# Ordering of the output-projection tail on the vector engine: the `o_ready` hand-over of split context batches between Pool, DVE, PE and SP

A Trainium2 kernel in raw Bass, reviewed for correctness before it was run.

## The reference

~~~python
import numpy as np
import jax
import jax.numpy as jnp
def _softmax(x, axis=-1):
    return jax.nn.softmax(x, axis=axis)
def _gelu(x):
    return jax.nn.gelu(x, approximate=True)
def _silu(x):
    return jax.nn.silu(x)
def _sigmoid(x):
    return jax.nn.sigmoid(x)
def _layernorm(x, axis=-1, eps=1e-05):
    m = jnp.mean(x, axis=axis, keepdims=True)
    v = jnp.var(x, axis=axis, keepdims=True)
    return (x - m) / jnp.sqrt(v + eps)
def _scatter_add(tgt, idx, src, axis=0):
    return tgt.at[idx].add(src)
def _segment_sum(src, seg, n):
    return jax.ops.segment_sum(src, seg, n)
kernel_name = 'mk_xattn_seq_d1_seqx_r4_582dd6'
def setup_inputs(seed: int=0):
    np.random.seed(seed)
    _w = jnp.asarray
    def _rec_inputs():
        import jax
        import jax.numpy as jnp
        _rk = jax.random.key(seed)
        x = -0.0003929 + 0.9999 * jax.random.normal(jax.random.fold_in(_rk, 1), (8, 256, 1024), jnp.float32)
        _lenS = 256 - jax.random.randint(jax.random.fold_in(_rk, 7), (8,), 0, max(1, 256 // 4) + 1, jnp.int32)
        _lenS2 = 256 - jax.random.randint(jax.random.fold_in(_rk, 8), (8,), 0, max(1, 256 // 4) + 1, jnp.int32)
        _ctx_4096P = jax.random.normal(jax.random.fold_in(_rk, 11), (8, 16, 1024), jnp.float32)
        _ctx_4096c = jax.random.dirichlet(jax.random.fold_in(_rk, 511), 0.3 * jnp.ones((16,), jnp.float32), (8, 256))
        _ctx_4096t = jnp.einsum('bsk,bkd->bsd', _ctx_4096c, _ctx_4096P)
        _ctx_4096t = _ctx_4096t * jax.lax.rsqrt(jnp.mean(jnp.square(_ctx_4096t)) + 1e-12) * 0.953939
        ctx_4096 = 2.81802e-05 + 1.00001 * (_ctx_4096t + 0.3 * jax.random.normal(jax.random.fold_in(_rk, 611), (8, 256, 1024), jnp.float32))
        return (x, ctx_4096)
    x, ctx_4096 = _rec_inputs()
    def _L0_xattn_setup():
        import jax, jax.numpy as jnp
        import numpy as np
        H = 1024
        NH = 32
        NKV = 8
        HD = H // NH
        R = 16
        SCALING = 32.0 / 16.0
        def _lora_linear(x, W, A, B):
            return x @ W + SCALING * (x @ A @ B)
        key = jax.random.key(seed)
        ks = jax.random.split(key, 16)
        d = {'hidden_states': jax.random.normal(ks[0], (4, 256, H), jnp.float32), 'traces': jax.random.normal(ks[1], (4, 256, H), jnp.float32), 'Wq': jax.random.normal(ks[2], (H, H), jnp.float32) * 0.02, 'Aq': jax.random.normal(ks[3], (H, R), jnp.float32) * 0.02, 'Bq': jax.random.normal(ks[4], (R, H), jnp.float32) * 0.02, 'Wk': jax.random.normal(ks[5], (H, NKV * HD), jnp.float32) * 0.02, 'Ak': jax.random.normal(ks[6], (H, R), jnp.float32) * 0.02, 'Bk': jax.random.normal(ks[7], (R, NKV * HD), jnp.float32) * 0.02, 'Wv': jax.random.normal(ks[8], (H, NKV * HD), jnp.float32) * 0.02, 'Av': jax.random.normal(ks[9], (H, R), jnp.float32) * 0.02, 'Bv': jax.random.normal(ks[10], (R, NKV * HD), jnp.float32) * 0.02, 'Wo': jax.random.normal(ks[11], (H, H), jnp.float32) * 0.02, 'Ao': jax.random.normal(ks[12], (H, R), jnp.float32) * 0.02, 'Bo': jax.random.normal(ks[13], (R, H), jnp.float32) * 0.02}
        return d
    _L0_xattn_all = _L0_xattn_setup()
    _L0_xattn_in = {k: v for k, v in _L0_xattn_all.items() if k in ('Wq', 'Aq', 'Bq', 'Wk', 'Ak', 'Bk', 'Wv', 'Av', 'Bv', 'Wo', 'Ao', 'Bo')}
    del _L0_xattn_all
    return {'x': x, 'ctx_4096': ctx_4096, 'L0_xattn_Wq': _L0_xattn_in['Wq'], 'L0_xattn_Aq': _L0_xattn_in['Aq'], 'L0_xattn_Bq': _L0_xattn_in['Bq'], 'L0_xattn_Wk': _L0_xattn_in['Wk'], 'L0_xattn_Ak': _L0_xattn_in['Ak'], 'L0_xattn_Bk': _L0_xattn_in['Bk'], 'L0_xattn_Wv': _L0_xattn_in['Wv'], 'L0_xattn_Av': _L0_xattn_in['Av'], 'L0_xattn_Bv': _L0_xattn_in['Bv'], 'L0_xattn_Wo': _L0_xattn_in['Wo'], 'L0_xattn_Ao': _L0_xattn_in['Ao'], 'L0_xattn_Bo': _L0_xattn_in['Bo']}
def reference(x, ctx_4096, L0_xattn_Wq, L0_xattn_Aq, L0_xattn_Bq, L0_xattn_Wk, L0_xattn_Ak, L0_xattn_Bk, L0_xattn_Wv, L0_xattn_Av, L0_xattn_Bv, L0_xattn_Wo, L0_xattn_Ao, L0_xattn_Bo):
    import jax
    import jax.numpy as jnp
    def _L0_xattn_ref(hidden_states, traces, Wq, Aq, Bq, Wk, Ak, Bk, Wv, Av, Bv, Wo, Ao, Bo):
        import jax, jax.numpy as jnp
        import numpy as np
        H = 1024
        NH = 32
        NKV = 8
        HD = H // NH
        R = 16
        SCALING = 32.0 / 16.0
        def _lora_linear(x, W, A, B):
            return x @ W + SCALING * (x @ A @ B)
        bsz, q_len, _ = hidden_states.shape
        t_len = traces.shape[1]
        groups = NH // NKV
        q = _lora_linear(hidden_states, Wq, Aq, Bq).reshape(bsz, q_len, NH, HD)
        q = jnp.transpose(q, (0, 2, 1, 3))
        k = _lora_linear(traces, Wk, Ak, Bk).reshape(bsz, t_len, NKV, HD)
        v = _lora_linear(traces, Wv, Av, Bv).reshape(bsz, t_len, NKV, HD)
        k = jnp.transpose(k, (0, 2, 1, 3))
        v = jnp.transpose(v, (0, 2, 1, 3))
        k = jnp.repeat(k, groups, axis=1)
        v = jnp.repeat(v, groups, axis=1)
        scores = jnp.einsum('bhqd,bhtd->bhqt', q, k) / jnp.sqrt(jnp.asarray(HD, q.dtype))
        attn = jax.nn.softmax(scores, axis=-1)
        context = jnp.einsum('bhqt,bhtd->bhqd', attn, v)
        context = jnp.transpose(context, (0, 2, 1, 3)).reshape(bsz, q_len, H)
        out = _lora_linear(context, Wo, Ao, Bo)
        return hidden_states + out
    x = _L0_xattn_ref(x, ctx_4096, L0_xattn_Wq, L0_xattn_Aq, L0_xattn_Bq, L0_xattn_Wk, L0_xattn_Ak, L0_xattn_Bk, L0_xattn_Wv, L0_xattn_Av, L0_xattn_Bv, L0_xattn_Wo, L0_xattn_Ao, L0_xattn_Bo)
    return x
_drawn_inputs = setup_inputs
def setup_inputs(seed=0):
    import zlib
    import numpy as np
    out = dict(_drawn_inputs(seed))
    spreads = {}
    factors = {'L0_xattn_Aq': 8.0, 'L0_xattn_Bq': 8.0, 'L0_xattn_Ak': 8.0, 'L0_xattn_Bk': 8.0}
    for name, (base, spread) in spreads.items():
        noise = np.random.default_rng([zlib.crc32(name.encode()), seed]).standard_normal(out[name].shape)
        drawn = base * np.exp(spread * noise) if base else spread * noise
        out[name] = jnp.asarray(drawn.astype(out[name].dtype))
    for name, factor in factors.items():
        out[name] = (out[name] * factor).astype(out[name].dtype)
    return out
~~~

## The kernel before

This version failed with a semaphore race:

~~~text
SemaphoreRace: DVE (I-3343) increments semaphore 176:o_ready from 1 to 2 and is not ordered after PE (I-5749)'s wait for it >= 1, which can be met by Pool (I-1459) (incremented it to 1) and also by this update: on hardware the wait may pass after either.
~~~

Parts that the change does not touch are left out, as marked.

~~~python
from contextlib import ExitStack
import concourse.bass as bass
from concourse import mybir
P = 128
NB = 8
S = 256
D = 1024
KT = D // P
HD = 32
NG = 8
GH = 4
KV = NG * HD
R = 4
LORA_SCALE = 2.0
SCORE_SCALE = float(HD) ** -0.5
SLOTS = 4 * NG
AHEAD = 4
RING = 4
M_ROWS = 8
KM = 3 * HD + M_ROWS
FIRST = 3
GROUP_MM = 3 * KT
FILL = 9
DMA = 16
F32 = mybir.dt.float32
F32R = mybir.dt.float32r
ALU = mybir.AluOpType
ACT = mybir.ActivationFunctionType
AXIS = mybir.AxisListType.X
PROLOGUE = [("k", 0, 0), ("k", 1, 0), ("v", 0, 0), ("q", 0, 0), ("q", 1, 0), ("q", 2, 0),
            ("q", 3, 0), ("v", 1, 0)]
PRO_Q = 3
BODY = [("q", 4, 0), ("q", 5, 0), ("q", 6, 0), ("q", 7, 0), ("k", 0, 1), ("k", 1, 1),
        ("q", 0, 1), ("q", 1, 1), ("q", 2, 1), ("q", 3, 1), ("v", 0, 1), ("v", 1, 1)]
LAST = [g for g in BODY if g[2] == 0]
PRO = len(PROLOGUE)
PER = len(BODY)
SPLITS_PER = sum(g[0] != "v" for g in BODY)
SPLITS_PRO = sum(g[0] != "v" for g in PROLOGUE)
assert PER * GROUP_MM == SLOTS * FILL
FOLD_KV, FOLD_Q, FOLD_O = 0, KT, 3 * KT
FOLDS = 5 * KT
WARM_UP = 48
FOLD_SLOTS = (8, 9, 12, 13) + tuple(range(16, 28))
LAST_FILL = 6
OUT_SLOT, OUT_FILL = 20, 6
EARLY, EARLY_FILL = 6, 7
W_RING = 6
def xattn(nc, xt, ct, xn, wq, wkv, wo, a4, b4kv, b4q, b4o, out):
    with ExitStack() as ctx:
        def sb(name, shape, dt):
            return ctx.enter_context(nc.sbuf_tensor(name, shape, dt))
        def sem(name):
            return ctx.enter_context(nc.semaphore(name))
# ... lines 55 to 93 left out
        banks = ctx.enter_context(nc.psum_tensor("banks", [P, 8, 512], F32))
# ... lines 95 to 99 left out
        q_dram = nc.dram_tensor("q_parts", [4, 2, P, S], F32, kind="Internal").ap()
        k_dram = nc.dram_tensor("k_parts", [2, 2, P, S], F32, kind="Internal").ap()
        ctx_dram = nc.dram_tensor("context", [NB, NG, P, S], F32, kind="Internal").ap()
# ... lines 103 to 153 left out
        first_lo = sem("first_lo")
        o_ready = sem("o_ready")
        o_mm = sem("o_mm")
        o_out = sem("o_out")
# ... lines 158 to 210 left out
        def _(sp):
# ... lines 212 to 439 left out
            def out_batch(v):
                if v + 2 < NB:
                    wait(o_ready, v)
                    load_ctx(v + 2, v % 2)
                for h in range(2):
# ... lines 445 to 459 left out
        def _(pool):
# ... lines 461 to 503 left out
            def first_split(j):
# ... lines 505 to 510 left out
                nc.gpsimd.tensor_tensor(cols[1], ctx_raw[1][:, j, :], cols[0],
                                        ALU.subtract).then_inc(o_ready if j == 3 else first_lo, 1)
            def slot(b, s, first, last):
                u, c = divmod(s, 4)
# ... lines 515 to 629 left out
                        w_high(f)
            for s in range(-AHEAD, FIRST + SLOTS):
                slot(0, s, True, False)
            with act.Fori(1, NB - 1) as b:
                for s in range(FIRST, FIRST + SLOTS):
                    slot(b, s, False, False)
            for s in range(FIRST, SLOTS + 4):
                slot(NB - 1, s, False, True)
            def o_high(v):
                act.wait_ge(ctx_in[v % 2], (v + 1) // 2 * 2 * DMA)
                act.wait_ge(o_mm, 4 * (v - 1))
                nc.scalar.activation(o_parts[v % 2][0][:].rearrange("p (a b) n -> p a (b n)", b=2), ctx_raw[v % 2],
                                     ACT.Copy).then_inc(o_hi_done, 1)
            for v in range(2, NB):
                o_high(v)
        @block.vector
        def _(dve):
            def build_stack(n):
                a_raw, b_raw, a_dst, b_dst, loads = lora_stack[n]
                half = a_raw.shape[1] // 2
                dve.wait_ge(lora_in[n], DMA * loads)
                nc.vector.tensor_copy(b_dst, b_raw).then_inc(lora_hi, 1)
                nc.vector.tensor_copy(a_dst[:, 0:half], a_raw[:, 0:half]).then_inc(lora_hi_a, 1)
                dve.wait_ge(lora_hi_a, n + 1)
                dve.wait_ge(lora_hi_act, n + 1)
                nc.vector.tensor_tensor(a_dst[64:128], a_raw[64:128], a_dst[64:128],
                                        ALU.subtract).then_inc(lora_ready, 1)
            def build_stack_o(step):
                a_raw, b_raw, a_dst, b_dst, loads = lora_stack[2]
                if step == 0:
                    dve.wait_ge(lora_in[2], DMA * loads)
                    nc.vector.tensor_copy(b_dst, b_raw).then_inc(lora_hi, 1)
                    nc.vector.tensor_copy(a_dst[:, 0:D // 2], a_raw[:, 0:D // 2]).then_inc(lora_hi_a, 1)
                elif step < 3:
                    rows = (slice(32, 64), slice(96, 128))[step - 1]
                    dve.wait_ge(lora_hi, 3)
                    nc.vector.tensor_tensor(b_dst[rows], b_raw[rows], b_dst[rows],
                                            ALU.subtract).then_inc(lora_b_ready, 1)
                else:
                    dve.wait_ge(lora_hi_a, 3)
                    dve.wait_ge(lora_hi_act, 3)
                    nc.vector.tensor_tensor(a_dst[64:128], a_raw[64:128], a_dst[64:128],
                                            ALU.subtract).then_inc(lora_ready, 1)
            def w_total(f):
                dve.wait_ge(fold_mm, f + 1)
                dve.wait_ge(*w_landed(f))
                if sums_to(f) > 2:
                    dve.wait_ge(w_lo_pool, sums_to(f) - 2)
                nc.vector.scalar_tensor_tensor(
                    out=sum_of(f), in0=fold_bank(f), scalar=LORA_SCALE, in1=w_raw_of(f),
                    op0=ALU.mult, op1=ALU.add).then_inc(w_summed, 1)
            def w_low(f):
                dve.wait_ge(w_hi_done, f + 1)
                nc.vector.scalar_tensor_tensor(
                    out=w_piece(f, 1), in0=fold_bank(f), scalar=LORA_SCALE, in1=w_piece(f, 0),
                    op0=ALU.mult, op1=ALU.subtract).then_inc(w_lo_dve, 1)
            def proj_low(kind, i, bank, group_id, splits, moves):
                src = proj_bank[bank][:, 0:S]
                if kind == "v":
                    dve.wait_ge(proj_mm, group_id + 1)
                    need(dve, v_moved, moves)
                    nc.vector.tensor_copy(v_new[:, i, :], src).then_inc(proj_out, 1)
                elif kind == "k":
                    dve.wait_ge(proj_hi, splits)
                    nc.vector.scalar_tensor_tensor(
                        out=k_stage[:, i, 1, :], in0=src, scalar=-SCORE_SCALE, in1=k_stage[:, i, 0, :],
                        op0=ALU.mult, op1=ALU.subtract).then_inc(proj_out, 1)
                else:
                    dve.wait_ge(proj_hi, splits)
                    nc.vector.tensor_tensor(q_stage[:, i % 2, 1, :], src, q_stage[:, i % 2, 0, :],
                                            ALU.subtract).then_inc(proj_out, 1)
            def row_max(b, s):
                u, c = divmod(s, 4)
                dve.wait_ge(scores_mm, b * SLOTS + (s + 1))
                nc.vector.tensor_reduce(out=neg_max[:, u % 2, 2 * c:2 * c + 2],
                                        in_=score_bank[c % 2].rearrange("p (h t) -> p h t", h=2),
                                        axis=AXIS, op=ALU.min).then_inc(max_done, 1)
            def split_max(b, u):
                both = neg_max[:, u % 2, :].rearrange("p (a h) -> p a h", a=2)
                hi, lo = (max_parts[:, :, 3 * HD + GH * i:3 * HD + GH * (i + 1)] for i in range(2))
                dve.wait_ge(max_done, b * SLOTS + (4 * u + 4))
                need(dve, max_turned, b * NG + u)
                nc.vector.tensor_copy(hi.bitcast(F32R), both).then_inc(max_hi, 1)
                dve.wait_ge(max_hi, b * NG + (u + 1))
                nc.vector.tensor_tensor(lo, both, hi, ALU.subtract).then_inc(max_split, 1)
            def place_max(b, u):
                rows = slice(3 * HD, KM)
                dve.wait_ge(max_turned, b * NG + (u + 1))
                nc.vector.tensor_tensor(q_stack[rows, u % RING],
                                        turned[rows].unsqueeze(1).broadcast_to([M_ROWS, GH, S]),
                                        head_mask[rows].unsqueeze(2).broadcast_to([M_ROWS, GH, S]),
                                        ALU.mult).then_inc(max_placed, 1)
            def reciprocal(b, u):
                dve.wait_ge(exp_done, b * SLOTS + (4 * u + 4))
                dve.wait_ge(max_turned, b * NG + (u + 1))
                nc.vector.reciprocal(max_parts[:, :, 0:GH],
                                     sums[:, u % 2, :].rearrange("p (a h) -> p a h", a=2)).then_inc(rsum_done, 1)
            def copy_rsums(b, u):
                dve.wait_ge(max_turned, b * NG + (u + 2))
                dve.wait_ge(r_spread[u % 2], b * (4 * DMA) + DMA * (u // 2 + 1))
                nc.vector.tensor_copy(r_rows[:, u % 2, :], turned[0:GH]).then_inc(r_copied, 1)
            def normalize(b, u):
                dve.wait_ge(r_spread[u % 2], b * (4 * DMA) + DMA * (u // 2 + 2))
                dve.wait_ge(ctx_mm, b * NG + (u + 1))
                dve.wait_ge(ctx_stored[u % 2], b * (4 * DMA) + DMA * (u // 2 + 1))
                nc.vector.tensor_tensor(ctx_stage[:, u % 2, :], ctx_bank, scales[:, u % 2, :],
                                        ALU.mult).then_inc(ctx_done, 1)
            def input_low(parts, j, hi_done, ready, count):
                cols = [t[:, 2 * j:2 * j + 2, :].rearrange("p a b -> p (a b)") for t in parts]
                dve.wait_ge(hi_done, count)
                nc.vector.tensor_tensor(cols[1], raw[:, j, :], cols[0], ALU.subtract).then_inc(ready, 1)
            build_stack(0)
            for f in range(0, FOLD_O, 2):
                if f == FOLD_Q:
                    build_stack(1)
                    for m in range(2):
                        proj_low("k", m, m, m, m + 1, None)
                    for j in range(4):
                        input_low(x_hl, j, x_hi_done, x_ready, j + 1)
                if f == 0:
                    for j in range(2):
                        input_low(c_hl, j, c_hi_done, c_ready, j + 1)
                w_total(f + 1)
                w_low(f)
                if f < 4:
                    input_low(c_hl, 2 + f // 2, c_hi_done, c_ready, 3 + f // 2)
                if f == FOLD_Q:
                    proj_low("v", 0, 0, PRO_Q - 1, None, 0)
            for g in range(EARLY - PRO_Q):
                proj_low("q", g, (g + PRO_Q) % 2, g + PRO_Q, 3 + g, None)
            dve.wait_ge(consts_ready, 4)
            def proj_lows(b, s, last):
                for i, (kind, gi, nxt) in enumerate(LAST if last else BODY):
                    if end_slot(i, last) + 1 == s:
                        proj_low(kind, gi, i % 2, b * PER + (PRO + i),
                                 split_number(i + 1, b) if kind != "v" and not last else
                                 b * SPLITS_PER + (SPLITS_PRO + i + 1),
                                 b + 1)
            def first_rows(j):
                half, qh = divmod(j, 2)
                cols = slice(512 * half, 512 * (half + 1))
                dve.wait_ge(rows_in[qh], DMA)
                dve.wait_ge(o_mm, j + 1)
                nc.vector.tensor_tensor(x_rows[qh][:, cols], first_out_bank(j), x_rows[qh][:, cols],
                                        ALU.add).then_inc(o_out, 1)
            def slot(b, s, first, last):
                u, c = divmod(s, 4)
                if last:
                    proj_lows(b, s, last)
                    if s > OUT_SLOT and (s - OUT_SLOT) % 4 == 0 and s <= OUT_SLOT + 16:
                        first_rows((s - OUT_SLOT) // 4 - 1)
                if s + AHEAD > 0 and not (last and s + AHEAD - 1 >= SLOTS):
                    row_max(b, s + AHEAD - 1)
                here = u >= 0 and not (last and u >= NG)
                if c == 0 and here:
                    split_max(b, u)
                if c == 2 and here:
                    place_max(b, u)
                if c == 2 and not (first and u < 1) and not (last and u > NG):
                    copy_rsums(b, u - 1)
                if c == 3 and here:
                    reciprocal(b, u)
                if c == 3 and not (first and u < 2):
                    normalize(b, u - 2)
                if first and s == 0:
                    proj_low("q", 3, EARLY % 2, EARLY, 6, None)
                if s < FIRST:
                    return
                if s == FIRST:
                    proj_low("v", 1, 1, b * PER + (PRO - 1), None, b)
                if first and s in (6, 11, 15, 19):
                    build_stack_o((6, 11, 15, 19).index(s))
                if last:
                    for f in fold_chunks(s):
                        w_total(f)
                else:
                    proj_lows(b, s, last)
            for s in range(-AHEAD, FIRST + SLOTS):
                slot(0, s, True, False)
            with dve.Fori(1, NB - 1) as b:
                for s in range(FIRST, FIRST + SLOTS):
                    slot(b, s, False, False)
            for s in range(FIRST, SLOTS + 8):
                slot(NB - 1, s, False, True)
            for h in range(2):
                dve.sem_inc(out_stored[h], DMA)
            def o_low(v):
                i = v % 2
                dve.wait_ge(o_hi_done, v - 1)
                hi, lo = (t[:].rearrange("p (a b) n -> p a (b n)", b=2) for t in o_parts[i])
                nc.vector.tensor_tensor(lo, ctx_raw[i], hi, ALU.subtract).then_inc(o_ready, 1)
            def rows_out(v, i):
                for h in range(2):
                    dve.wait_ge(rows_in[h], v * DMA + DMA)
                    dve.wait_ge(out_stored[h], v * DMA + DMA)
                    for half in range(2):
                        dve.wait_ge(o_mm, v * 4 + (2 * h + half + 1))
                        cols = slice(512 * half, 512 * (half + 1))
                        nc.vector.tensor_tensor(out_rows[h][:, cols], out_bank(i, h, half),
                                                x_rows[h][:, cols], ALU.add).then_inc(o_out, 1)
            for v in range(1, NB):
                if v + 1 < NB:
                    o_low(v + 1)
                rows_out(v, v % 2)
        @block.tensor
        def _(pe):
            def fold_mms(f):
                before = f - (4 if f < FOLD_O else 1)
                if before >= (0 if f < FOLD_O else FOLD_O):
                    if pe_adds(before):
                        pe.wait_ge(w_lo_dve, adds_to(before))
                    else:
                        pe.wait_ge(w_summed, sums_to(before))
                bank = fold_bank(f)
                if pe_adds(f):
                    pe.wait_ge(*w_landed(f))
                if f < FOLD_Q:
                    pieces = [(slice(KV * i, KV * (i + 1)), lora_kv_a[:, D * i + P * f:D * i + P * (f + 1)],
                               lora_kv_b[:, KV * i:KV * (i + 1)]) for i in range(2)]
                else:
                    kt, half = fold_tile(f)
                    lora_a, lora_b = lora_of(f)
                    pieces = [(slice(0, 512), lora_a[:, P * kt:P * (kt + 1)],
                               lora_b[:, 512 * half:512 * (half + 1)])]
                for cols, a, b in pieces:
                    if pe_adds(f):
                        nc.tensor.matmul(bank[:, cols], half_ident[:], w_raw_of(f)[:, cols],
                                         start=True, stop=False)
                    last = nc.tensor.matmul(bank[:, cols], a, b, start=not pe_adds(f), stop=True)
                last.then_inc(fold_mm, 1)
            def group_step(kind, i, bank, k):
                kt, product = divmod(k, 3)
                w_part, t_part = ((0, 0), (0, 1), (1, 0))[product]
                if kind == "q":
                    lhs, rhs = w_hl[w_part][:, kt, P * i:P * (i + 1)], x_hl[t_part][:, kt, :]
                elif kind == "k":
                    lhs, rhs = wkv_hl[w_part][:, kt, P * i:P * (i + 1)], c_hl[t_part][:, kt, :]
                else:
                    lhs, rhs = c_hl[t_part][:, kt, P * i:P * (i + 1)], wkv_hl[w_part][:, kt, KV:2 * KV]
                mm = nc.tensor.matmul(proj_bank[bank][:, 0:S], lhs, rhs, start=(k == 0),
                                      stop=(k == GROUP_MM - 1))
                if k == GROUP_MM - 1:
                    mm.then_inc(proj_mm, 1)
            def inputs_ready(kind, i, k, batches):
                if i == 0 and kind in "qk" and k % 6 == 0:
                    pe.wait_ge(x_ready if kind == "q" else c_ready, batches * 4 + (k // 6 + 1))
            def scores(b, s):
                u, c = divmod(s, 4)
                qh, hp = divmod(c, 2)
                if c == 0:
                    stacks_ready(b + u // NG, u % NG)
                need(pe, exp_done, b * SLOTS + (s - 1))
                for h in range(2):
                    last = nc.tensor.matmul(
                        score_bank[c % 2][:, S * h:S * (h + 1)],
                        q_stack[0:3 * HD, u % RING, 2 * hp + h, P * qh:P * (qh + 1)],
                        k_stack[0:3 * HD, u % NG, :], start=True, stop=True)
                last.then_inc(scores_mm, 1)
            def stacks_ready(b, g):
                pe.wait_ge(q_stacked[g % RING], b * (6 * DMA) + 3 * DMA * (g // RING + 1))
                if g % 4 == 0:
                    pe.wait_ge(k_stacked[g // 4], b * (3 * DMA) + 3 * DMA)
            def turn_max(b, u, drained):
                if not drained:
                    pe.wait_ge(max_split, b * NG + (u + 1))
                need(pe, rsum_done, b * NG + u)
                need(pe, max_placed, b * NG + u)
                need(pe, r_copied, b * NG + (u - 1))
                for qh in range(2):
                    last = nc.tensor.transpose(turned[:, P * qh:P * (qh + 1)], max_parts[:, qh, :], ident[:])
                last.then_inc(max_turned, 1)
            def scores_t(b, u, j):
                t, hp = divmod(j, 2)
                if j == 0:
                    pe.wait_ge(max_placed, b * NG + (u + 1))
                need(pe, st_exp, b * SLOTS + (4 * u + j - 1))
                nc.tensor.matmul(
                    st_bank[j % 2], k_stack[0:KM, u % NG, P * t:P * (t + 1)],
                    q_stack[0:KM, u % RING, 2 * hp:2 * hp + 2, :].rearrange("p a b -> p (a b)"),
                    start=True, stop=True).then_inc(st_mm, 1)
            def context(b, u):
                need(pe, ctx_done, b * NG + u)
                pe.wait_ge(st_exp, b * SLOTS + (4 * u + 4))
                if u == 0:
                    pe.wait_ge(v_moved, b + 1)
                for t in range(2):
                    for h in range(GH):
                        last = nc.tensor.matmul(
                            ctx_bank[HD * h:HD * (h + 1), :],
                            v_sb[:, t, HD * (u % NG):HD * (u % NG + 1)],
                            probs_t[:, u % 2, t, h, :], start=(t == 0), stop=(t == 1),
                            tile_position=(0, HD * h))
                last.then_inc(ctx_mm, 1)
            def out_step(i, bank, qh, half, k):
                kt, product = divmod(k, 3)
                w_part, t_part = ((0, 0), (0, 1), (1, 0))[product]
                mm = nc.tensor.matmul(
                    bank, o_parts[i][t_part][:, kt, P * qh:P * (qh + 1)],
                    wo_piece(w_part, kt, half),
                    start=(k == 0), stop=(k == GROUP_MM - 1))
                if k == GROUP_MM - 1:
                    mm.then_inc(o_mm, 1)
            pe.wait_ge(ident_ready, 1)
            with pe.Fori(0, WARM_UP // 8) as _:
                for _ in range(8):
                    nc.tensor.transpose(proj_bank[0][:, 0:P], ident[:], ident[:])
            pe.wait_ge(ident_ready, 2)
            stack_ready(pe, 0)
            for f in range(FOLD_Q):
                fold_mms(f)
            for j, (kind, i, _) in enumerate(PROLOGUE):
                if j == PRO_Q:
                    stack_ready(pe, 1)
                    for f in range(FOLD_Q, FOLD_O):
                        fold_mms(f)
                if j == EARLY:
                    break
                if j >= 2:
                    pe.wait_ge(proj_out, j - 1)
                for k in range(GROUP_MM):
                    inputs_ready(kind, i, k, 0)
                    if j == 0 and k % 3 == 0:
                        lows_done(pe, k // 3)
                    if j == PRO_Q and k % 3 == 0:
                        lows_done(pe, FOLD_Q + 2 * (k // 3) + 1)
                    group_step(kind, i, j % 2, k)
            pe.wait_ge(consts_ready, 4)
            def slot(b, s, first, last):
                u, c = divmod(s, 4)
                if c == 2 and u >= 0:
                    turn_max(b, u, last and u >= NG)
                if not (first and u < 1) and not (last and u > NG):
                    scores_t(b, u - 1, c)
                if s < FIRST:
                    lo = EARLY_FILL * (s + AHEAD)
                    groups, todo = PROLOGUE[EARLY:], range(lo, lo + EARLY_FILL)
                else:
                    fill = LAST_FILL if last else FILL
                    lo = fill * (s - FIRST)
                    groups, todo = LAST if last else BODY, range(lo, lo + fill)
                for k in todo:
                    j, step = divmod(k, GROUP_MM)
                    if j >= len(groups):
                        break
                    kind, i, nx = groups[j]
                    if step == 0:
                        pe.wait_ge(proj_out, EARLY + j - 1 if s < FIRST else
                                   b * PER + (PRO + j - 1))
                        if last and j >= 2:
                            pe.wait_ge(w_summed, sums_to(FOLD_O + 2 * j - 3))
                    if nx:
                        inputs_ready(kind, i, step, b + 1)
                    group_step(kind, i, j % 2, step)
                if last:
                    for f in fold_chunks(s):
                        if f == FOLD_O:
                            stack_ready(pe, 2)
                        if f in (FOLD_O, FOLD_O + 2, FOLD_O + 4):
                            pe.wait_ge(proj_out, b * PER + (PRO + 1 + (f - FOLD_O) // 2))
                        fold_mms(f)
                    j, part = out_group(s)
                    if j is not None:
                        half, qh = divmod(j, 2)
                        if s == OUT_SLOT:
                            pe.wait_ge(c_ready, 4 * NB + 4)
                            pe.wait_ge(proj_out, b * PER + (PRO + len(LAST)))
                        if part == 0 and j == 1:
                            pe.wait_ge(o_out, 1)
                        if part == 0 and j >= 2:
                            pe.wait_ge(exp_done, b * SLOTS + (SLOTS - 3 + j))
                        for k in range(OUT_FILL * part, OUT_FILL * (part + 1)):
                            if qh == 0 and k % 3 == 0:
                                lows_done(pe, FOLD_O + KT * half + k // 3)
                            out_step(0, first_out_bank(j), qh, half, k)
                if c == 0 and not (first and u < 2):
                    context(b, u - 2)
                if not (last and s + AHEAD >= SLOTS):
                    scores(b, s + AHEAD)
            for s in range(-AHEAD, FIRST + SLOTS):
                slot(0, s, True, False)
            with pe.Fori(1, NB - 1) as b:
                for s in range(FIRST, FIRST + SLOTS):
                    slot(b, s, False, False)
            for s in range(FIRST, SLOTS + 5):
                slot(NB - 1, s, False, True)
            def out_batch(v, i, first):
                pe.wait_ge(o_ready, v)
                for qh in range(2):
                    if first and qh:
                        pe.wait_ge(ctx_done, NB * NG)
                    for half in range(2):
                        if not first:
                            pe.wait_ge(o_out, v * 4 + (2 * qh + half - 7))
                        for k in range(GROUP_MM):
                            out_step(i, out_bank(i, qh, half), qh, half, k)
            out_batch(1, 1, True)
            pe.wait_ge(o_out, 4)
            with pe.Fori(1, NB // 2) as pair:
                for i in range(2):
                    out_batch(pair * 2 + i, i, False)
def kernel(**inputs):
# ... lines 1031 to 1058 left out
    args = [nc.dram_tensor(n, a.shape, mybir.dt.from_np(a.dtype), kind="ExternalInput").ap()
            for n, a in arrays.items()]
    out = nc.dram_tensor("out", (NB, S, D), F32, kind="ExternalOutput").ap()
# ... lines 1062 to 1065 left out
~~~

## The change

The output projection consumes each batch's context as high and low parts, and `o_ready` counts the batches whose parts are complete. Pool prepares batch 1 while attention is still finishing, and DVE completes batches 2 to 7 in its tail. The change makes DVE wait for Pool's count before it adds its own. Count `v` then always means that batches 1 to `v` are ready, in that order, for both PE and SP.

~~~diff
--- before.py
+++ after.py
@@ -826,8 +826,9 @@
                         dve.wait_ge(o_mm, v * 4 + (2 * h + half + 1))
                         cols = slice(512 * half, 512 * (half + 1))
                         nc.vector.tensor_tensor(out_rows[h][:, cols], out_bank(i, h, half),
                                                 x_rows[h][:, cols], ALU.add).then_inc(o_out, 1)
+            dve.wait_ge(o_ready, 1)
             for v in range(1, NB):
                 if v + 1 < NB:
                     o_low(v + 1)
                 rows_out(v, v % 2)
~~~

## The check

The check is the build for the chip, then a run in the instruction-level simulator with its race detector on. The run must end, and the outputs must be finite and agree with the reference within bounds. The ways it can end:

A. it passes
B. a data race: two accesses to the same memory (SBUF, PSUM or DRAM) that nothing orders, a PSUM bank conflict among them
C. a semaphore race: a wait that different increments can meet, or an increment or clear that is not ordered with a wait and can change what the wait sees
D. deadlock or hang: instructions wait on each other for ever, whether the build finds the cycle, the simulator stops, or the run times out
E. NaN or inf turns up in an output or on the way
F. wrong values: finite, but they differ from the reference by more than the check allows
G. a read of memory that was never written or still holds another tile's data, or an access out of bounds
H. the build refuses the kernel: no space, an operand or instruction that the hardware rules do not allow, or a check of the builder such as low-precision accumulation
I. the chip stops the program with an error

## The review, before the run

**`o_ready`, the semaphore the change is about.** Pool increments it once, at `first_split(3)`, through `then_inc(o_ready if j == 3 else first_lo, 1)`. DVE increments it in `o_low(v)` for v = 2..7. The total is 1 + 6 = 7. PE waits for 1 in `out_batch(1, 1, True)` and for 2..7 in the `Fori`. SP waits for `v` before `load_ctx(v + 2, v % 2)`, which is at most 5. The counts fit.

Before the change, nothing ordered DVE's first increment against Pool's. PE's wait for 1 could therefore be met by batch 2's `o_low` while batch 1 was unfinished.

Now `dve.wait_ge(o_ready, 1)` stands before the loop. At that point only Pool can have raised the count, because every DVE increment is later in DVE's program. Pool's 0→1 thus happens before DVE's 1→2, and any pass of a wait for 1 implies Pool's update. The later increments all come from DVE in program order. SP's wait for 1 is covered the same way.

DVE's increment is still not ordered after PE's wait. The remaining doubt is whether the detector accepts ordered increments, or demands that the increment follow the wait. It must already accept ordered increments from one engine. For example, DVE may raise `o_out` to 5 without being ordered after PE's `pe.wait_ge(o_out, 4)`. A happens-before test covers the cross-engine case too.

**Deadlock from the new wait.** The old report shows that Pool reached 1 before DVE's `o_low(2)` raised the count. Pool's path therefore does not need anything in the DVE tail. DVE's `normalize`, `first_rows` and both `sem_inc` calls precede the new wait, so PE's `ctx_done` wait is still served. Safe.

**`o_parts` reuse.** `o_high(v)` waits `o_mm >= 4 * (v - 1)`, so all groups of batches 0..v-2 are finished. `o_low(v)` waits `o_hi_done >= v - 1`, which is exactly that `o_high`. For v = 3 this means `o_mm` 8, after batch 1 has left `o_parts[1]`. Safe.

**`ctx_raw` reuse.** SP reloads slot `v % 2` only after `o_ready >= v`, which follows the low split, itself after the high split. The `ctx_in` thresholds are 32, 64, 64, 96, 96, 128 for v = 2..7. They match two DMAs per load, with batch 0 not loaded through slot 0. Safe as far as the code shows.

**PSUM banks in the tail.** From v = 3 on, `o_out >= v*4 + (2*qh + half - 7)` is the evacuation count of the same bank in batch v-2. For v = 2 the first threshold is 1, and the explicit `pe.wait_ge(o_out, 4)` is stronger. For v = 3 the first is 5, batch 1's first group. `rows_out` waits `o_mm` v*4+1..v*4+4 in the order PE finishes. Safe.

**`out_rows`, `x_rows`.** `out_stored[h] >= 16v + 16` equals DVE's own 16 plus v stores, provided batch 0's store also counts. The same primed form appears in `ctx_stored`. SP's lines are hidden, so a wait there for only 16 on `out_stored` would be ambiguous between the prime and the store. DVE had already issued those increments when the old run stopped, which makes an undetected fault there unlikely.

**`first_lo`.** Three of Pool's four splits signal `first_lo`, and only the fourth signals `o_ready`. The ordering between them sits in hidden lines. PE probably read part of `o_parts[1]` before the old error, without complaint.

**Shapes, dtypes, numerics.** The change adds no instruction that touches data. Arithmetic and layouts are unchanged, and the three-product high/low scheme is the same in the tail as elsewhere. The projection beyond batch 1 was not reached in the failed run, so its values are unproven.

**Least trust.** It goes to the detector's treatment of PE's wait for `o_ready >= 1`, then to SP's hidden handling of `out_stored`.

Chances: A 0.72, B 0.06, C 0.11, D 0.04, E 0.01, F 0.04, G 0.01, H 0.01, I 0.00.

Forecast: A

## The result

The version passed the check.

## Why

**The two incrementers of `o_ready`.** Pool raises the count once, through `then_inc(o_ready if j == 3 else first_lo, 1)`. DVE raises it six times, in `o_low(2)` to `o_low(7)`, because the loop `for v in range(1, NB)` calls `o_low(v + 1)` while `v + 1 < NB`.

In the earlier version nothing held DVE's first increment behind Pool's. The report says so: PE's wait for 1 "can be met by Pool (I-1459) (incremented it to 1) and also by this update". In the order that happened to be simulated, Pool came first, since DVE's step was "from 1 to 2". The fault was that the other order was possible. PE could then have begun batch 1 on the strength of batch 2's split.

**What the new line orders.** `dve.wait_ge(o_ready, 1)` stands before every `o_low` in DVE's program. When it runs, DVE has added nothing, so only Pool can satisfy it. Pool's step 0 to 1 therefore precedes DVE's step 1 to 2, and DVE's own steps follow in program order. Each value has one possible producer: 1 is Pool's, and v from 2 to 7 is `o_low(v)`.

This covers PE's `pe.wait_ge(o_ready, v)` in `out_batch` and also the SP wait `wait(o_ready, v)` before `load_ctx(v + 2, v % 2)`.

DVE's step to 2 is still not ordered after PE's wait for 1, and the version passes. The detector thus accepted this early increment, where the one that meets the wait was already ordered before it.

**Why the wait does not hang.** The earlier report shows Pool's increment done before `o_low(2)` raised the count. `o_low(2)` is the first instruction of that loop with an effect. Pool's increment therefore needs nothing that DVE does after the new line. The two `dve.sem_inc(out_stored[h], DMA)` calls stay in front of it.

**The rest of the tail.**
- `o_high(v)` waits for `o_mm` at `4 * (v - 1)`, so batches 0 to v-2 have left `o_parts[v % 2]`.
- `o_low(v)` waits for `o_hi_done` at `v - 1`, the count of `o_high(2)` to `o_high(v)`.
- An output bank is used again after `o_out` reaches `v * 4 + (2 * qh + half - 7)`. With four steps per batch, that is, from v = 3 on, the evacuation of the same group of batch v-2; for v = 2, whose batch 0 went through `first_out_bank` in another order, the earlier `pe.wait_ge(o_out, 4)` covers all four groups. For v = 3 the first threshold is 5, batch 1's first group.
- `rows_out` takes `o_mm` in the order in which PE finishes its groups.

**Slips that would have broken it (not run).** A wait for 2 would hang: DVE would stand at it ahead of its own `o_low(2)`, and Pool alone can bring the count only to 1. A wait placed after the first `o_low` would leave the original race, because DVE's first increment would already stand ahead of it.

**What decides, and what stays open.** The two versions differ in this one line. The first failed with a report that names this semaphore, and the second passed. That ties the line to the race.

It does not show whether the earlier version would ever have given wrong values, nor how near the outputs come to their bounds. The parts of SP, ACT and Pool that are left out are covered only by the pass.

## On a chip

The hand-over should carry over: the Trainium skill, page "GPSIMD Engine Reference", says a Pool instruction completes only when all eight cores are done and its writes have landed, and the code attaches Pool's count to the subtract itself. The pass does not settle how long DVE stands at the new wait on a chip, nor whether the products of the high and low parts round there as they did in the simulator; nothing shown measures either.

## The review in hindsight

The review was right, and the deciding step was "At that point only Pool can have raised the count, because every DVE increment is later in DVE's program." It also took the evidence against a hang from the old report's "from 1 to 2", which is sound.

One supporting argument was weaker than it was put. The review says that the detector "must already accept ordered increments from one engine" and gives `o_out` reaching 5 as the example. That increment lies in `rows_out(1, 1)`, after `o_low(2)` in DVE's program, and the reported update was `o_low(2)`'s own. The earlier run is therefore no evidence for it.

A better example was in the visible attention code. For batch 0, PE's `scores` for s = 1 raises `scores_mm` to 2, and no wait in the lines shown puts it after DVE's `dve.wait_ge(scores_mm, b * SLOTS + (s + 1))` for s = 0. That code comes before the tail on both engines, and the report did not name it. The review did mark the detector's rule as its point of least trust, and the pass settles it for this increment.

## What to carry to other kernels

When two engines increment one semaphore, list for each threshold which increments can meet it; there should be exactly one such set. If a second engine could arrive first, let it wait for the first engine's final count before its own first increment, as one wait did here. Then check that the awaited count can be reached without anything the waiting engine does after that line, or the race becomes a hang.
